# A change to a kernel

A Trainium2 kernel in Tile. Each change is traced through the code before it is run; then its result is given, and at the end why.

## The inputs

From the reference program:

~~~python
kernel_name = 'mk_conv_preact_d2_conv_nchw768_ffd36f'
def setup_inputs(seed: int = 0):
    np.random.seed(seed)
    _w = jnp.asarray
    def _rec_inputs():
        import jax
        import jax.numpy as jnp
        _gk = jax.random.key(seed)
        x = -0.0001538 + 1 * jax.random.normal(jax.random.fold_in(_gk, 1), (8, 768, 32, 32), jnp.float32)
        return x
    x = _rec_inputs()
    def _L0_conv_setup():
        import jax, jax.numpy as jnp
        import numpy as np
        NUM_HEADS = 12
        key = jax.random.key(seed)
        k1, k2, k3 = jax.random.split(key, 3)
        B, C, H, W = (8, 768, 32, 32)
        x = jax.random.normal(k1, (B, C, H, W), dtype=jnp.float32)
        W_qkv = jax.random.normal(k2, (3 * C, C), dtype=jnp.float32) * C ** (-0.5)
        W_proj = jax.random.normal(k3, (C, C), dtype=jnp.float32) * C ** (-0.5)
        b_proj = jnp.zeros((C,), dtype=jnp.float32)
        return {'x': x, 'W_qkv': W_qkv, 'W_proj': W_proj, 'b_proj': b_proj}
    _L0_conv_all = _L0_conv_setup()
    _L0_conv_in = {k: v for k, v in _L0_conv_all.items() if k in ('W_qkv', 'W_proj', 'b_proj', )}
    del _L0_conv_all
    def _L1_conv_setup():
        import jax, jax.numpy as jnp
        import numpy as np
        K = 7
        PAD = K // 2
        EPS = 1e-12
        def _offsets():
            offs = []
            offs += [(i, i) for i in range(K)]
            offs += [(i, K // 2) for i in range(K)]
            offs += [(i, K - 1 - i) for i in range(K)]
            offs += [(K // 2, i) for i in range(K)]
            return offs
        key = jax.random.key(seed)
        k1, k2, k3 = jax.random.split(key, 3)
        B, C, H, W = (8, 768, 64, 64)
        OUT_C = 768
        feature = jax.random.normal(k1, (B, C, H, W), dtype=jnp.float32)
        conv_w = jax.random.normal(k2, (OUT_C, C + 4 * K), dtype=jnp.float32) * 0.02
        conv_b = jax.random.normal(k3, (OUT_C,), dtype=jnp.float32) * 0.02
        return {'feature': feature, 'conv_w': conv_w, 'conv_b': conv_b}
    _L1_conv_all = _L1_conv_setup()
    _L1_conv_in = {k: v for k, v in _L1_conv_all.items() if k in ('conv_w', 'conv_b', )}
    del _L1_conv_all
    return {
        "x": x,
        "L0_conv_W_qkv": _L0_conv_in["W_qkv"],
        "L0_conv_W_proj": _L0_conv_in["W_proj"],
        "L0_conv_b_proj": _L0_conv_in["b_proj"],
        "L1_conv_conv_w": _L1_conv_in["conv_w"],
        "L1_conv_conv_b": _L1_conv_in["conv_b"],
    }
~~~

## The kernel

This version passes the check below.

~~~python
import concourse.bass as bass
import concourse.tile as tile
from concourse import bass_isa, mybir
from concourse._compat import with_exitstack
from concourse.masks import make_identity
F32 = mybir.dt.float32
AF = mybir.ActivationFunctionType
ALU = mybir.AluOpType
AX = mybir.AxisListType
PSUM = bass.MemoryType.PSUM
DRAM = bass.MemoryType.DRAM
P = 128
NB, C, H, W = 8, 768, 32, 32
N = H * W
J = C // P
NH, HD = 12, 64
HP = NH // 2
MT = N // P
HF = N // 2
GN_EPS = 1e-5
NORM_EPS2 = 1e-24
STEP = (33, 32, 31, 1)
PAD = 99
WIN = P + PAD
ROW = PAD + N + PAD
NCORR = 28
NROW = 14
HH = NH // 2
STEPS = 4
AHEAD, LAG = 3, 4
TAIL = 13.0
EXP, SUM, STEP_US = 1.08, 1.28, 1.92
def windows(ap, *dims):
    return bass.AP(tensor=ap.tensor, offset=ap.offset, ap=[list(d) for d in dims])
class Clock:
    def __init__(self):
        self.now, self.count, self.jobs = 0.0, 0, []
        self.act, self.rows, self.poll = 0.0, ([], []), lambda: None
    def after(self, us, job):
        self.count += 1
        self.jobs.append((self.now + us, self.count, job))
    def act_work(self, us, may, job, row=0):
        self.rows[row].append((us, may, job))
    def feed_act(self):
        while self.act <= self.now + 1.0:
            self.poll()
            firsts = [(row, row[0][1]()) for row in self.rows if row]
            can = [(max(at - self.act, 0.0) > 0.3, n) for n, (_, at) in enumerate(firsts) if at is not None]
            if not can:
                return
            row, at = firsts[min(can)[1]]
            us, _, job = row.pop(0)
            self.act = max(self.act, at, self.now - 2.0) + us
            job()
    def pass_time(self, us):
        until = self.now + us
        while True:
            self.feed_act()
            due = min(self.jobs, key=lambda j: j[:2], default=None)
            if due is None or due[0] > until:
                break
            self.jobs.remove(due)
            self.now = max(self.now, due[0])
            due[2]()
        self.now = until
        self.feed_act()
    def settle(self):
        while self.jobs:
            self.pass_time(1.0)
@with_exitstack
def two_layers(ctx, tc, x, wkv, wproj, bproj, wconv, wcorr, bconv, out):
    nc = tc.nc
    def pool(name, bufs, **kw):
        return ctx.enter_context(tc.tile_pool(name=name, bufs=bufs, **kw))
    const = pool("const", 1)
    xnpool = pool("xnpool", 1)
    x1pool = pool("x1pool", 1)
    fpool = pool("fpool", 1)
    vopool = pool("vopool", HP)
    o0pool = pool("o0pool", 1)
    wpool = pool("wpool", 2)
    bcpool = pool("bcpool", 4)
    bkpool = pool("bkpool", 2)
    expool = pool("expool", 2 * AHEAD)
    rdpool = pool("rdpool", 1)
    junkpool = pool("junkpool", 1)
    wk = pool("wk", 3)
    uvpool = pool("uvpool", 1)
    st = pool("st", 1)
    mm = pool("mm", 3, space=PSUM)
    avp = pool("avp", 2, space=PSUM)
    smp = pool("smp", 1, space=PSUM)
    dpool = pool("dpool", 4, space=DRAM)
    dconst = pool("dconst", 1, space=DRAM)
    ctx.enter_context(tc.manual_schedule())
    clock = Clock()
    later = clock
    ready = set()
    def work(shape, name):
        return wk.tile(shape, F32, tag="wk", name=name)
    def psum(shape, name):
        return mm.tile(shape, F32, tag="mm", name=name)
    def small(name):
        return smp.tile([P, 512], F32, tag="sm", name=name)
    xv = x.rearrange("b (p j) n -> b p j n", j=J)
    ov = out.rearrange("b (p j) n -> b p j n", j=J)
    def load(pl, tag, b):
        t = pl.tile([P, J, N], F32, tag=tag, name=f"{tag}{b}")
        for j in range(J):
            nc.sync.dma_start(out=t[:, j, :], in_=xv[b, :, j, :])
        return t
    kinds = {"k": wkv[:, :, 0:C], "v": wkv[:, :, C : 2 * C], "p": wproj, "c": wconv}
    uses = ["k", "v"]
    for b in range(NB + 1):
        uses += ["c"] * (b > 0) + ["k"] * (b + 1 < NB) + ["p"] * (b < NB) + ["v"] * (b + 1 < NB)
    loaded = []
    def load_weights(engine=None):
        if len(loaded) < len(uses):
            kind = uses[len(loaded)]
            w = wpool.tile([P, J * C], F32, tag="w", name=f"w{kind}{len(loaded)}")
            src = kinds[kind]
            if kind in "kv":
                w3 = w.rearrange("p (j c) -> p j c", j=J)
                for j in range(J):
                    (engine or nc.sync).dma_start(out=w3[:, j, :], in_=src[:, j, :])
            else:
                nc.sync.dma_start(out=w.rearrange("p (a i m) -> p a i m", a=J, i=J), in_=src)
            loaded.append((kind, w))
    used = []
    def weights(kind):
        used.append(kind)
        at, w = loaded[len(used) - 1]
        assert at == kind
        return w.rearrange("p (j c) -> p j c", j=J) if kind in "kv" else w.rearrange("p (a i m) -> p a i m", a=J, i=J)
    xn = load(xnpool, "xn", 0)
    load_weights(nc.scalar)
    load_weights(nc.scalar)
    ident = const.tile([P, P], F32, name="ident")
    make_identity(nc, ident)
    group = const.tile([P, P // 4, 4], F32, name="group")
    nc.gpsimd.memset(group, 0.25)
    for base, sign in ((0, 1), (3, -1)):
        nc.gpsimd.affine_select(
            out=group, in_=group, compare_op=ALU.is_ge, fill=0.0, base=base,
            pattern=[[-4 * sign, P // 4], [0, 4]], channel_multiplier=sign,
        )
    group_m = group.rearrange("p g r -> p (g r)")
    mask = const.tile([P, 4, 3], F32, name="mask")
    nc.gpsimd.memset(mask, 1.0)
    for q in range(0, P, W):
        for line, base, cm in ((0, W - 2, -1), (2, -1, 1), (3, W - 2, -1)):
            nc.gpsimd.affine_select(
                out=mask[q : q + W, line, :], in_=mask[q : q + W, line, :], compare_op=ALU.is_ge,
                fill=0.0, base=base, pattern=[[-1, 3]], channel_multiplier=cm,
            )
    mask_m = mask.rearrange("p l j -> p (l j)")
    neghalf = const.tile([P, 4], F32, name="neghalf")
    nc.gpsimd.memset(neghalf, -0.5)
    wcorr_sb = const.tile([P, J, P], F32, name="wcorr_sb")
    nc.gpsimd.memset(wcorr_sb, 0.0)
    cs = const.tile([P, 2, HF], F32, name="cs")
    nc.gpsimd.memset(cs, 0.0)
    bproj_sb = const.tile([P, J], F32, name="bproj_sb")
    bconv_sb = const.tile([P, J], F32, name="bconv_sb")
    nc.sync.dma_start(out=bproj_sb, in_=bproj)
    nc.sync.dma_start(out=bconv_sb, in_=bconv)
    nc.sync.dma_start(out=wcorr_sb[0:NCORR, :, :], in_=wcorr)
    rows = [dconst.tile([NROW, ROW], F32, name=f"rows{i}") for i in range(2)]
    zero = work([NROW, PAD], "zero")
    nc.vector.memset(zero, 0.0)
    for r in rows:
        nc.sync.dma_start(out=r[:, 0:PAD], in_=zero)
        nc.sync.dma_start(out=r[:, PAD + N : ROW], in_=zero)
    def gn_tile(name):
        return st.tile([P, 2 * J, 6], F32, tag="bn", bufs=2, name=name)
    def gn_stats(bn, t, j, hf):
        nc.vector.bn_stats(out=bn[:, 2 * j + hf, :], in_=t[:, j, hf * HF : (hf + 1) * HF])
    class Norm:
        def __init__(self, bn, name):
            self.name = name
            self.mv = st.tile([P, 2], F32, tag="mv", bufs=2, name=f"mv{name}")
            nc.vector.bn_aggr(out=self.mv, in_=bn)
        def means(self):
            name, mv = self.name, self.mv
            pm = small(f"pm{name}")
            nc.tensor.matmul(pm[:, 0:1], lhsT=group_m, rhs=mv[:, 0:1], start=True, stop=True)
            self.mean = st.tile([P, 1], F32, tag="mean", bufs=2, name=f"mean{name}")
            nc.vector.tensor_copy(self.mean, pm[:, 0:1])
            d = st.tile([P, 1], F32, tag="d", name=f"d{name}")
            nc.vector.tensor_tensor(d, mv[:, 0:1], self.mean, ALU.subtract)
            self.e = st.tile([P, 1], F32, tag="e", bufs=2, name=f"e{name}")
            nc.vector.scalar_tensor_tensor(self.e, d, d, mv[:, 1:2], ALU.mult, ALU.add)
        def spreads(self):
            name = self.name
            pv = small(f"pv{name}")
            nc.tensor.matmul(pv[:, 0:1], lhsT=group_m, rhs=self.e, start=True, stop=True)
            ve = st.tile([P, 1], F32, tag="ve", name=f"ve{name}")
            nc.vector.tensor_scalar(ve, pv[:, 0:1], GN_EPS, None, ALU.add)
            self.rstd = st.tile([P, 1], F32, tag="rstd", bufs=2, name=f"rstd{name}")
            nc.gpsimd.tensor_tensor(self.rstd, ve, neghalf[:, 0:1], ALU.pow)
        def apply(self, to, src):
            for j in range(J):
                nc.vector.tensor_scalar(to[:, j, :], src[:, j, :], self.mean, self.rstd, ALU.subtract, ALU.mult)
    def first_norm(b, xn, wait):
        bn = gn_tile(f"bn1_{b}")
        for j in range(J):
            for hf in range(2):
                gn_stats(bn, xn, j, hf)
        norm = Norm(bn, f"a{b}")
        later.after(wait, norm.means)
        later.after(wait + 4.0, norm.spreads)
        def apply():
            norm.apply(xn, xn)
            ready.add(("xn", b))
        later.after(wait + 6.0, apply)
    def head_m2(bn, m2, name):
        d = st.tile([P, MT * HH], F32, tag="hd", name=f"hd{name}")
        s = st.tile([P, MT * HH], F32, tag="hs", name=f"hs{name}")
        nc.vector.tensor_tensor(d, bn[:, :, 1], bn[:, :, 4], ALU.subtract)
        nc.vector.tensor_tensor(s, bn[:, :, 2], bn[:, :, 5], ALU.add)
        nc.vector.tensor_tensor(d, d, d, ALU.mult)
        nc.vector.scalar_tensor_tensor(m2.rearrange("p t h -> p (t h)"), d, float(HD // 4), s, ALU.mult, ALU.add)
    def to_rows(cols, dr, name):
        pt = small(f"pt{name}")
        nc.tensor.transpose(pt[0 : MT * HH, 0:P], cols.rearrange("p t h -> p (t h)"), ident)
        rs = work([MT * HH, P], f"rs{name}")
        nc.vector.tensor_copy(rs, pt[0 : MT * HH, 0:P])
        for t in range(MT):
            nc.sync.dma_start(out=dr[:, t * P : (t + 1) * P], in_=rs[t * HH : (t + 1) * HH, :])
    class Layer0:
        def __init__(self, b, xn, kind):
            self.b, self.xn, self.kind = b, xn, kind
            self.m2, self.dr = [], []
        def group(self, half, t):
            b, kind = self.b, self.kind
            name = f"{kind}{b}_{half}_{t}"
            if half == 0 and t == 0:
                self.w = weights(kind)
            if t == 0:
                self.bn = st.tile([P, MT * HH, 6], F32, tag="hbn", name=f"{kind}bn{b}_{half}")
            ps = psum([P, 384], name)
            for j in range(J):
                nc.tensor.matmul(
                    ps, lhsT=self.xn[:, j, t * P : (t + 1) * P], rhs=self.w[:, j, half * 384 : half * 384 + 384],
                    start=j == 0, stop=j == J - 1,
                )
            self.keep(ps, half, t)
            for h in range(HH):
                nc.vector.bn_stats(out=self.bn[:, t * HH + h, :], in_=ps[:, h * HD : (h + 1) * HD])
            if t == MT - 1:
                m2 = st.tile([P, MT, HH], F32, tag=f"{kind}m2", bufs=4 if kind == "v" else 2, name=f"m2{name}")
                head_m2(self.bn, m2, name)
                self.m2.append(m2)
                self.dr.append(dpool.tile([HH, N], F32, tag=f"{kind}dr", name=f"dr{name}"))
                self.spread(half)
                if half == 1:
                    load_weights()
        def to_dram(self, cols, half):
            to_rows(cols, self.dr[half], f"{self.kind}{self.b}_{half}")
            ready.add((self.kind, self.b, half))
    class Keys(Layer0):
        def __init__(self, b, xn):
            super().__init__(b, xn, "k")
            self.nk = []
        def keep(self, ps, half, t):
            pass
        def spread(self, half):
            b, m2 = self.b, self.m2[half]
            top = st.tile([P, HH], F32, tag="top", name=f"top{b}_{half}")
            nc.vector.tensor_reduce(top, m2.rearrange("p t h -> p h t"), AX.X, ALU.max)
            most = st.tile([P, HH], F32, tag="most", name=f"most{b}_{half}")
            nc.gpsimd.partition_all_reduce(most, top, P, bass_isa.ReduceOp.max)
            nk = st.tile([P, MT, HH], F32, tag="nk", bufs=4, name=f"nk{b}_{half}")
            self.nk.append(nk)
            def scaled():
                for t in range(MT):
                    nc.vector.tensor_tensor(nk[:, t, :], m2[:, t, :], most, ALU.subtract)
                nc.vector.tensor_scalar(nk, nk, HD ** -0.5 / (HD - 1) ** 2, None, ALU.mult)
                later.after(5.0, lambda: self.to_dram(nk, half))
            later.after(2.0, scaled)
    class Values(Layer0):
        def __init__(self, b, xn):
            super().__init__(b, xn, "v")
            self.vt = [vopool.tile([P, MT, 2, HD], F32, tag="vo", name=f"v{b}_{hp}") for hp in range(HP)]
        def keep(self, ps, half, t):
            for i in range(3):
                to = self.vt[3 * half + i][:, t, :, :]
                at = ps[:, i * P : (i + 1) * P].rearrange("p (e d) -> p e d", e=2)
                if half == 0:
                    nc.scalar.copy(to, at)
                else:
                    nc.vector.tensor_copy(to, at)
        def spread(self, half):
            later.after(5.0, lambda: self.to_dram(self.m2[half], half))
    class Pair:
        def __init__(self, b, hp, keys, values, ot):
            half = hp // 3
            self.b, self.hp, self.half, self.vt, self.ot = b, hp, half, values.vt[hp], ot
            self.keys, self.values = keys, values
            self.rows_at = {}
            self.over, self.spread_at = False, None
            self.exs = {}
            self.passes = {"e": 0, "s": 0}
        def heads(self):
            return [(e, 2 * self.hp + e - HH * self.half) for e in range(2)]
        def rows(self, kind):
            pl, of = (bcpool, self.values) if kind == "c" else (bkpool, self.keys)
            out = []
            for e, h in self.heads():
                bc = pl.tile([P, N], F32, tag=f"b{kind}", name=f"b{kind}{self.b}_{self.hp}_{e}")
                nc.sync.dma_start(out=bc, in_=windows(of.dr[self.half][h : h + 1, :], (0, P), (1, N)))
                out.append(bc)
            setattr(self, f"b{kind}", out)
            self.rows_at[kind] = clock.now + 7.0
        def exponentials(self, t):
            self.exs[t] = []
            for e, h in self.heads():
                ex = expool.tile([P, N], F32, tag="ex", name=f"ex{self.b}_{self.hp}_{e}_{t}")
                nc.scalar.activation(ex, self.bc[e], AF.Exp, scale=self.keys.nk[self.half][:, t, h : h + 1])
                self.exs[t].append(ex)
            self.passes["e"] += 1
        def denominators(self, t, e):
            if t == 0 and e == 0:
                self.sums = st.tile([P, 2, MT], F32, tag="sums", bufs=2, name=f"sums{self.b}_{self.hp}")
            h = self.heads()[e][1]
            junk = junkpool.tile([P, N], mybir.dt.bfloat16, tag="junk", name=f"junk{self.b}_{self.hp}_{e}_{t}")
            nc.scalar.activation(
                junk, self.bk[e], AF.Exp, scale=self.values.m2[self.half][:, t, h : h + 1],
                accum_out=self.sums[:, e, t : t + 1],
            )
            self.passes["s"] += e
            if t == MT - 1 and e == 1:
                later.after(max(0.0, clock.act - clock.now) + 0.5, self.invert)
        def products(self, t):
            if t == 0:
                self.av = avp.tile([P, 2, HF], F32, tag="av", name=f"av{self.b}_{self.hp}")
            exs = self.exs.pop(t)
            for hf in range(2):
                for e in range(2):
                    nc.tensor.matmul(
                        self.av[e * HD : (e + 1) * HD, hf, :], lhsT=self.vt[:, t, e, :],
                        rhs=exs[e][:, hf * HF : (hf + 1) * HF], start=t == 0, stop=t == MT - 1,
                    )
            if t == MT - 1:
                self.over = True
                self.try_finish()
        def invert(self):
            self.inv = st.tile([P, 2 * MT], F32, tag="inv", bufs=2, name=f"inv{self.b}_{self.hp}")
            nc.vector.reciprocal(self.inv, self.sums.rearrange("p e t -> p (e t)"))
            later.after(4.0, self.spread)
        def spread(self):
            b, hp = self.b, self.hp
            self.spread_at = clock.now
            self.try_finish()
            pt = small(f"it{b}_{hp}")
            nc.tensor.transpose(pt[0 : 2 * MT, 0:P], self.inv, ident)
            row = work([2 * MT, P], f"ir{b}_{hp}")
            nc.vector.tensor_copy(row, pt[0 : 2 * MT, 0:P])
            dr = dpool.tile([2 * MT, P], F32, tag="inv", name=f"di{b}_{hp}")
            nc.sync.dma_start(out=dr, in_=row)
            self.rd = rdpool.tile([P, N], F32, tag="rd", name=f"rd{b}_{hp}")
            for e in range(2):
                nc.sync.dma_start(
                    out=self.rd[e * HD : (e + 1) * HD, :], in_=windows(dr[e * MT : e * MT + 1, :], (0, HD), (1, N))
                )
        def try_finish(self):
            if self.over and self.spread_at is not None:
                later.after(max(STEP_US + 1.0, self.spread_at + 6.5 - clock.now), self.finish)
        def finish(self):
            for hf in range(2):
                at = slice(hf * HF, (hf + 1) * HF)
                nc.vector.tensor_tensor(self.ot[:, at], self.av[:, hf, :], self.rd[:, at], ALU.mult)
            ready.add(("ot", self.b, self.hp))
    class Attention:
        def __init__(self, b, keys, values, ots):
            self.b = b
            self.pairs = [Pair(b, hp, keys, values, ots[hp]) for hp in range(HP)]
            self.made = self.done = self.summed = 0
            clock.poll = self.load_rows
            for pair in self.pairs:
                for t in range(MT):
                    self.exp_work(pair, t)
                    self.sum_work(pair, t)
        def sum_work(self, pair, t):
            for e in range(2):
                clock.act_work(
                    SUM, lambda: pair.rows_at.get("k"), lambda e=e: self.denominators(pair, t, e), 1
                )
        def denominators(self, pair, t, e):
            pair.denominators(t, e)
            self.summed += e
        def exp_work(self, pair, t):
            def may():
                if "c" not in pair.rows_at or self.made - self.done >= AHEAD or self.made - self.summed > LAG:
                    return None
                return max(pair.rows_at["c"], clock.now if self.made - self.done == AHEAD - 1 else 0.0)
            def job():
                pair.exponentials(t)
                self.made += 1
                self.exp_at = clock.act
            clock.act_work(2 * EXP, may, job)
        def load_rows(self):
            for hp, pair in enumerate(self.pairs):
                of = pair.values
                for kind, back, letter, count in (("c", 2, "v", "e"), ("k", 1, "k", "s")):
                    free = hp < back or self.pairs[hp - back].passes[count] == MT
                    if kind not in pair.rows_at and free and (letter, self.b, pair.half) in ready:
                        pair.rows(kind)
        def over(self):
            return self.done == HP * MT
        def can_run(self):
            return self.made >= self.done + AHEAD and self.exp_at <= clock.now + 1.0
        def run(self):
            hp, t0 = divmod(self.done, MT)
            for t in range(t0, t0 + STEPS):
                while t not in self.pairs[hp].exs:
                    clock.pass_time(0.25)
                self.pairs[hp].products(t)
                self.done += 1
                clock.pass_time(STEP_US)
    class Project:
        def __init__(self, b, ots, x1):
            self.b, self.ots, self.x1 = b, ots, x1
            self.bn = gn_tile(f"bn2_{b}")
        def start(self, n):
            hf, i = n // J, n % J
            if n == 0:
                self.w, self.ps = weights("p"), {}
            self.ps[n] = psum([P, HF], f"pr{self.b}_{n}")
            for hp in range(HP - 1):
                self.product(n, hp)
        def product(self, n, hp):
            hf, i = n // J, n % J
            nc.tensor.matmul(
                self.ps[n], lhsT=self.w[:, hp, i, :], rhs=self.ots[hp][:, hf * HF : (hf + 1) * HF],
                start=hp == 0, stop=hp == HP - 1,
            )
        def end(self, n):
            hf, i = n // J, n % J
            self.product(n, HP - 1)
            to = self.x1[:, i, hf * HF : (hf + 1) * HF]
            nc.vector.scalar_tensor_tensor(to, self.ps.pop(n), bproj_sb[:, i : i + 1], to, ALU.add, ALU.add)
            gn_stats(self.bn, self.x1, i, hf)
            if n == 2 * J - 1:
                load_weights()
    class Corr:
        def __init__(self, b, f):
            self.b, self.f = b, f
        def gram(self, t):
            b, f = self.b, self.f
            if t % 4 == 0:
                self.dd = st.tile([P, 4, NROW - 1], F32, tag="dd", bufs=2, name=f"dd{b}_{t}")
            n = min(WIN, N - t * P)
            ps = psum([P, WIN], f"gr{b}_{t}")
            for j in range(J):
                nc.tensor.matmul(
                    ps[:, :n], lhsT=f[:, j, t * P : (t + 1) * P], rhs=f[:, j, t * P : t * P + n],
                    start=j == 0, stop=j == J - 1,
                )
            if n < WIN:
                nc.vector.memset(ps[:, n:WIN], 0.0)
            for k, o in enumerate([0] + [s * j for s in STEP for j in (1, 2, 3)]):
                sc = st.tile([P, P], F32, tag="sc", name=f"sc{b}_{t}_{k}")
                nc.vector.tensor_tensor_reduce(
                    out=sc, in0=ps[:, o : o + P], in1=ident, scale=1.0, scalar=0.0,
                    op0=ALU.mult, op1=ALU.add, accum_out=self.dd[:, t % 4, k : k + 1],
                )
            if t % 4 == 3:
                self.scale(t // 4, self.dd)
        def scale(self, hf, dd):
            b = self.b
            m = st.tile([P, 4], F32, tag="m", name=f"m{b}_{hf}")
            nc.vector.tensor_scalar(m, dd[:, :, 0], NORM_EPS2, None, ALU.max)
            rn = st.tile([P, 4], F32, tag="rn", name=f"rn{b}_{hf}")
            nc.gpsimd.tensor_tensor(rn, m, neghalf, ALU.pow)
            def columns():
                dn = st.tile([P, 4, NROW], F32, tag="dn", bufs=2, name=f"dn{b}_{hf}")
                nc.vector.tensor_copy(dn[:, :, 0], rn)
                nc.vector.tensor_tensor(dn[:, :, 13], dd[:, :, 0], rn, ALU.mult)
                for q in range(4):
                    nc.vector.scalar_tensor_tensor(
                        dn[:, q, 1:13], dd[:, q, 1:13], rn[:, q : q + 1], mask_m, ALU.mult, ALU.mult
                    )
                later.after(5.0, lambda: to_dram(dn))
            def to_dram(dn):
                pt = small(f"ct{b}_{hf}")
                nc.tensor.transpose(pt[0 : 4 * NROW, 0:P], dn.rearrange("p q r -> p (q r)"), ident)
                cr = work([4 * NROW, P], f"cr{b}_{hf}")
                nc.vector.tensor_copy(cr, pt[0 : 4 * NROW, 0:P])
                for q in range(4):
                    at = PAD + hf * HF + q * P
                    nc.sync.dma_start(out=rows[b % 2][:, at : at + P], in_=cr[q * NROW : (q + 1) * NROW, :])
                if hf == 1:
                    self.gather()
            later.after(2.5, columns)
        def gather(self, hf=0):
            b, r = self.b, rows[self.b % 2]
            at = PAD + hf * HF
            u = cs[0:NCORR, hf, :]
            v = uvpool.tile([NCORR, HF], F32, tag="uv", name=f"v{b}_{hf}")
            nc.sync.dma_start(out=u[0:12, :], in_=r[1:13, at : at + HF])
            nc.sync.dma_start(out=v[12:28, :], in_=windows(r[0:1, at:], (0, 16), (1, HF)))
            nc.sync.dma_start(out=u[24:28, :], in_=windows(r[13:14, at:], (0, 4), (1, HF)))
            for line, s in enumerate(STEP):
                k = 3 * line
                nc.sync.dma_start(out=v[k : k + 3, :], in_=windows(r[0:1, at + s :], (s, 3), (1, HF)))
                nc.sync.dma_start(
                    out=u[12 + k : 15 + k, :], in_=windows(r[1 + k : 2 + k, at - s :], (ROW - s, 3), (1, HF))
                )
            def product():
                nc.vector.tensor_tensor(u, u, v, ALU.mult)
                ready.add(("cs", b, hf))
                if hf == 0:
                    self.gather(1)
            later.after(6.0, product)
    class Conv:
        def __init__(self, b, f, x1, after):
            self.b, self.f, self.x1, self.after = b, f, x1, after
            self.parts = {(n, part) for n in range(2 * J) for part in "fc"}
        def corr(self, ps, n, start):
            nc.tensor.matmul(ps, lhsT=wcorr_sb[:, n % J, :], rhs=cs[:, n // J, :], start=start, stop=True)
        def group(self, n):
            hf, i = n // J, n % J
            at = slice(hf * HF, (hf + 1) * HF)
            joined = ("cs", self.b, hf) in ready
            if n == 0:
                self.w = weights("c")
            ps = psum([P, HF], f"cv{self.b}_{n}")
            for j in range(J):
                nc.tensor.matmul(
                    ps, lhsT=self.w[:, j, i, :], rhs=self.f[:, j, at], start=j == 0, stop=j == J - 1 and not joined
                )
            if joined:
                self.corr(ps, n, False)
            to = self.x1[:, i, at]
            nc.vector.scalar_tensor_tensor(to, ps, bconv_sb[:, i : i + 1], to, ALU.add, ALU.add)
            self.done(n, "fc" if joined else "f")
            if n == 2 * J - 1:
                load_weights()
            return None if joined else (0.9, ("cs", self.b, hf), lambda: self.late(n))
        def late(self, n):
            hf, i = n // J, n % J
            ps = psum([P, HF], f"cc{self.b}_{n}")
            self.corr(ps, n, True)
            to = self.x1[:, i, hf * HF : (hf + 1) * HF]
            nc.vector.tensor_tensor(to, ps, to, ALU.add)
            self.done(n, "c")
        def done(self, n, parts):
            hf = n // J
            self.parts -= {(n, part) for part in parts}
            if not any(m // J == hf for m, _ in self.parts):
                at = slice(hf * HF, (hf + 1) * HF)
                nc.sync.dma_start(out=ov[self.b, :, :, at], in_=self.x1[:, :, at])
            if not self.parts:
                later.after(12.0, self.after)
    def always(unit):
        return lambda: unit() and None
    def layer0_units(of, halves, gate=None):
        return [(3.9, gate, always(lambda half=half, t=t: of.group(half, t))) for half in halves for t in range(MT)]
    def layer1_units(b, f, x1, after):
        corr, conv = Corr(b, f), Conv(b, f, x1, after)
        out = []
        for n in range(2 * J):
            if n < MT:
                out.append((2.4, None, always(lambda t=n: corr.gram(t))))
            out.append((5.2, None, lambda n=n: conv.group(n)))
        return out
    def do(unit):
        more = unit[2]()
        clock.pass_time(unit[0])
        return [more] if more else []
    def pick(rest, last):
        can = [n for n, r in enumerate(rest) if r[1] is None or r[1] in ready]
        other = [n for n in can if rest[n][0] > 1.0 or last > 1.0]
        return rest.pop((other or can)[0]) if can else None
    def work_off(rest, attention=None):
        last = 9.0
        while rest or (attention and not attention.over()):
            if attention and not attention.over():
                clock.feed_act()
                if attention.can_run():
                    attention.run()
                    last = 9.0
                    continue
                if sum(r[0] for r in rest) <= TAIL:
                    clock.pass_time(0.5)
                    continue
            unit = pick(rest, last)
            if unit is None:
                clock.pass_time(0.5)
            else:
                last = unit[0]
                rest[:0] = do(unit)
    first_norm(0, xn, 1.0)
    clock.settle()
    x1s = [load(x1pool, "x1", 0)]
    keys, values = Keys(0, xn), Values(0, xn)
    first = layer0_units(keys, (0,)) + layer0_units(values, (0,))
    work_off(first)
    f = None
    for b in range(NB + 1):
        rest, attention = [], None
        if b == 0:
            rest += layer0_units(keys, (1,))
        if b < NB:
            ots = [o0pool.tile([P, N], F32, tag="o0", name=f"o0_{b}")]
            ots += [values.vt[hp].rearrange("p t r d -> p (t r d)") for hp in range(HP - 1)]
            rest += layer0_units(values, (1,))
            attention = Attention(b, keys, values, ots)
        if b:
            rest += layer1_units(b - 1, f, x1, (lambda b=b: x1s.append(load(x1pool, "x1", b))) if b < NB else bool)
        if b + 1 < NB:
            def next_image(b=b):
                t = load(xnpool, "xn", b + 1)
                next_keys.xn = t
                clock.after(14.0, lambda: first_norm(b + 1, t, 10.0))
            next_keys = Keys(b + 1, None)
            last = next(n for n, r in enumerate(rest) if n + 1 == MT * (1 + (b == 0)))
            us, gate, unit = rest[last]
            rest[last] = (us, gate, always(lambda unit=unit: (unit(), next_image())))
            rest += layer0_units(next_keys, (0, 1), ("xn", b + 1))
        work_off(rest, attention)
        if b < NB:
            while len(x1s) <= b:
                clock.pass_time(0.5)
            x1 = x1s[b]
            project = Project(b, ots, x1)
            for n in range(3):
                project.start(n)
                clock.pass_time(4.3)
            while ("ot", b, HP - 1) not in ready:
                clock.pass_time(0.5)
            for n in range(2 * J):
                if n > 2:
                    project.start(n)
                project.end(n)
                clock.pass_time(5.2 if n > 2 else 0.9)
            norm = Norm(project.bn, f"b{b}")
            later.after(3.0, norm.means)
            later.after(6.0, norm.spreads)
            f = fpool.tile([P, J, N], F32, tag="f", name=f"f{b}")
            later.after(8.0, lambda: norm.apply(f, x1))
            if b + 1 < NB:
                keys, values = next_keys, Values(b + 1, xn=next_keys.xn)
                work_off(layer0_units(values, (0,)))
            else:
                clock.settle()
    clock.settle()
def kernel(**inputs):
    import numpy as _np
    import concourse.bacc as _bacc
    from concourse.bass_utils import run_bass_kernel_spmd as _run
    a = {k: _np.asarray(v) for k, v in inputs.items()}
    lines, ahead = range(4), range(1, 4)
    order = [7 * l + 3 + j for l in lines for j in ahead]
    order += [7 * l + 3 - j for l in lines for j in ahead]
    order += [7 * l + 3 for l in lines]
    w = a["L1_conv_conv_w"]
    arrays = {
        "x": a["x"].reshape(NB, C, N),
        "wkv": a["L0_conv_W_qkv"][C:].T.reshape(P, J, 2 * C),
        "wproj": a["L0_conv_W_proj"].reshape(P, J, HP, P).transpose(3, 2, 1, 0),
        "bproj": a["L0_conv_b_proj"].reshape(P, J),
        "wconv": w[:, :C].reshape(P, J, P, J).transpose(2, 3, 1, 0),
        "wcorr": w[:, C:][:, order].reshape(P, J, NCORR).transpose(2, 1, 0),
        "bconv": a["L1_conv_conv_b"].reshape(P, J),
    }
    arrays = {f"in_{k}_dram": _np.ascontiguousarray(v) for k, v in arrays.items()}
    nc = _bacc.Bacc("TRN2", target_bir_lowering=False, num_devices=1)
    args = [
        nc.dram_tensor(k, v.shape, mybir.dt.from_np(v.dtype), kind="ExternalInput").ap() for k, v in arrays.items()
    ]
    args.append(nc.dram_tensor("out_0_dram", (NB, C, N), F32, kind="ExternalOutput").ap())
    with tile.TileContext(nc) as tc:
        two_layers(tc, *args)
    r = _run(nc, [arrays], core_ids=[0])
    return r.results[0]["out_0_dram"].reshape(NB, C, H, W)
~~~

## The check

Each version is built for the chip and then run in the instruction-level simulator with its race detector on. The run must end, and the outputs must be finite and agree with the reference within bounds. A version can fail by a data race, a semaphore race, a deadlock, NaN or inf, wrong values, a read of memory that it has not written, or a refusal by the build. The simulator fills memory that was never written with NaN and refuses most reads of bytes that still belong to an earlier tile. Tile gives a tile its slot at its first write; tiles of one tag take their slots in the order in which the code first writes them, while other ready work may be reordered; a deadlock over slots is found when the kernel is built. The race detector takes semaphore waits and drains, with what follows from them, as order. Queue order serves between TensorE's matmuls and transposes, except in the row-tile case below; on another engine it does not order a compute instruction's write after an earlier compute instruction's read, whatever the distance. It also counts as data races, when nothing orders them, two engines on one PSUM bank and 32-partition quadrant, reads included; two matmuls from different row tiles of one tiling mode into one bank and quadrant; and two Pool instructions in which different Q7 cores both read or both write the same 16 partitions, the cores being counted from each operand's start partition. A wait on an engine's compute instruction covers its earlier compute instructions. Most reads of SBUF or PSUM bytes last written under another tensor's name are refused, padding included.

## Change 1, to the kernel above

~~~diff
--- before.py
+++ after.py
@@ -25,9 +25,11 @@
 ROW = PAD + N + PAD
 NCORR = 28
 NROW = 14
+RG, RW = 3, 32
 HH = NH // 2
 STEPS = 4
 AHEAD, LAG = 3, 4
+SUMMED = 2
 TAIL = 13.0
 EXP, SUM, STEP_US = 1.08, 1.28, 1.92
 def windows(ap, *dims):
@@ -104,10 +106,10 @@
         return smp.tile([P, 512], F32, tag="sm", name=name)
     xv = x.rearrange("b (p j) n -> b p j n", j=J)
     ov = out.rearrange("b (p j) n -> b p j n", j=J)
-    def load(pl, tag, b):
+    def load(pl, tag, b, engines=(nc.sync,)):
         t = pl.tile([P, J, N], F32, tag=tag, name=f"{tag}{b}")
         for j in range(J):
-            nc.sync.dma_start(out=t[:, j, :], in_=xv[b, :, j, :])
+            engines[j % len(engines)].dma_start(out=t[:, j, :], in_=xv[b, :, j, :])
         return t
     kinds = {"k": wkv[:, :, 0:C], "v": wkv[:, :, C : 2 * C], "p": wproj, "c": wconv}
     uses = ["k", "v"]
@@ -132,7 +134,7 @@
         at, w = loaded[len(used) - 1]
         assert at == kind
         return w.rearrange("p (j c) -> p j c", j=J) if kind in "kv" else w.rearrange("p (a i m) -> p a i m", a=J, i=J)
-    xn = load(xnpool, "xn", 0)
+    xn = load(xnpool, "xn", 0, (nc.sync, nc.scalar))
     load_weights(nc.scalar)
     load_weights(nc.scalar)
     ident = const.tile([P, P], F32, name="ident")
@@ -154,17 +156,20 @@
                 fill=0.0, base=base, pattern=[[-1, 3]], channel_multiplier=cm,
             )
     mask_m = mask.rearrange("p l j -> p (l j)")
+    ones = const.tile([P, HD], F32, name="ones")
+    nc.gpsimd.memset(ones, 1.0)
     neghalf = const.tile([P, 4], F32, name="neghalf")
     nc.gpsimd.memset(neghalf, -0.5)
-    wcorr_sb = const.tile([P, J, P], F32, name="wcorr_sb")
+    wcorr_sb = const.tile([RG * RW, J, P], F32, name="wcorr_sb")
     nc.gpsimd.memset(wcorr_sb, 0.0)
-    cs = const.tile([P, 2, HF], F32, name="cs")
+    cs = const.tile([RG * RW, 2, HF], F32, name="cs")
     nc.gpsimd.memset(cs, 0.0)
     bproj_sb = const.tile([P, J], F32, name="bproj_sb")
     bconv_sb = const.tile([P, J], F32, name="bconv_sb")
     nc.sync.dma_start(out=bproj_sb, in_=bproj)
     nc.sync.dma_start(out=bconv_sb, in_=bconv)
-    nc.sync.dma_start(out=wcorr_sb[0:NCORR, :, :], in_=wcorr)
+    for r in range(RG):
+        nc.sync.dma_start(out=wcorr_sb[r * RW : r * RW + NCORR, :, :], in_=wcorr)
     rows = [dconst.tile([NROW, ROW], F32, name=f"rows{i}") for i in range(2)]
     zero = work([NROW, PAD], "zero")
     nc.vector.memset(zero, 0.0)
@@ -297,6 +302,7 @@
             half = hp // 3
             self.b, self.hp, self.half, self.vt, self.ot = b, hp, half, values.vt[hp], ot
             self.keys, self.values = keys, values
+            self.summed = b in (0, NB - 1) and hp >= SUMMED
             self.rows_at = {}
             self.over, self.spread_at = False, None
             self.exs = {}
@@ -341,13 +347,34 @@
                         self.av[e * HD : (e + 1) * HD, hf, :], lhsT=self.vt[:, t, e, :],
                         rhs=exs[e][:, hf * HF : (hf + 1) * HF], start=t == 0, stop=t == MT - 1,
                     )
-            if t == MT - 1:
+            if self.summed:
+                if t == 0:
+                    self.acc = [bkpool.tile([P, N], F32, tag="bk", name=f"acc{self.b}_{self.hp}_{e}") for e in range(2)]
+                for acc, ex in zip(self.acc, exs):
+                    if t == 0:
+                        nc.vector.tensor_copy(acc, ex)
+                    else:
+                        nc.vector.tensor_tensor(acc, acc, ex, ALU.add)
+                if t == MT - 1:
+                    later.after(6.0, self.sum_up)
+            elif t == MT - 1:
                 self.over = True
                 self.try_finish()
+        def sum_up(self):
+            self.rd = rdpool.tile([P, N], F32, tag="rd", name=f"rd{self.b}_{self.hp}")
+            for hf in range(2):
+                at = slice(hf * HF, (hf + 1) * HF)
+                den = psum([P, HF], f"den{self.b}_{self.hp}_{hf}")
+                for e in range(2):
+                    nc.tensor.matmul(
+                        den[e * HD : (e + 1) * HD, :], lhsT=ones, rhs=self.acc[e][:, at], start=True, stop=True
+                    )
+                nc.vector.reciprocal(self.rd[:, at], den)
+            later.after(3.0, self.finish)
         def invert(self):
             self.inv = st.tile([P, 2 * MT], F32, tag="inv", bufs=2, name=f"inv{self.b}_{self.hp}")
             nc.vector.reciprocal(self.inv, self.sums.rearrange("p e t -> p (e t)"))
-            later.after(4.0, self.spread)
+            later.after(4.0 if self.hp == HP - 1 else 7.0, self.spread)
         def spread(self):
             b, hp = self.b, self.hp
             self.spread_at = clock.now
@@ -383,9 +410,14 @@
                     self.sum_work(pair, t)
         def sum_work(self, pair, t):
             for e in range(2):
+                if pair.summed:
+                    clock.act_work(0.0, lambda: 0.0, lambda e=e: self.skip(e), 1)
+                    continue
                 clock.act_work(
                     SUM, lambda: pair.rows_at.get("k"), lambda e=e: self.denominators(pair, t, e), 1
                 )
+        def skip(self, e):
+            self.summed += e
         def denominators(self, pair, t, e):
             pair.denominators(t, e)
             self.summed += e
@@ -402,7 +434,7 @@
         def load_rows(self):
             for hp, pair in enumerate(self.pairs):
                 of = pair.values
-                for kind, back, letter, count in (("c", 2, "v", "e"), ("k", 1, "k", "s")):
+                for kind, back, letter, count in (("c", 2, "v", "e"), ("k", 1, "k", "s"))[: 1 if pair.summed else 2]:
                     free = hp < back or self.pairs[hp - back].passes[count] == MT
                     if kind not in pair.rows_at and free and (letter, self.b, pair.half) in ready:
                         pair.rows(kind)
@@ -474,7 +506,7 @@
             rn = st.tile([P, 4], F32, tag="rn", name=f"rn{b}_{hf}")
             nc.gpsimd.tensor_tensor(rn, m, neghalf, ALU.pow)
             def columns():
-                dn = st.tile([P, 4, NROW], F32, tag="dn", bufs=2, name=f"dn{b}_{hf}")
+                dn = st.tile([P, 4, NROW], F32, tag="dn", name=f"dn{b}_{hf}")
                 nc.vector.tensor_copy(dn[:, :, 0], rn)
                 nc.vector.tensor_tensor(dn[:, :, 13], dd[:, :, 0], rn, ALU.mult)
                 for q in range(4):
@@ -509,7 +541,9 @@
                 )
             def product():
                 nc.vector.tensor_tensor(u, u, v, ALU.mult)
-                ready.add(("cs", b, hf))
+                for r in range(1, RG):
+                    nc.sync.dma_start(out=cs[r * RW : r * RW + NCORR, hf, :], in_=u)
+                later.after(4.0, lambda: ready.add(("cs", b, hf)))
                 if hf == 0:
                     self.gather(1)
             later.after(6.0, product)
@@ -517,39 +551,39 @@
         def __init__(self, b, f, x1, after):
             self.b, self.f, self.x1, self.after = b, f, x1, after
             self.parts = {(n, part) for n in range(2 * J) for part in "fc"}
-        def corr(self, ps, n, start):
-            nc.tensor.matmul(ps, lhsT=wcorr_sb[:, n % J, :], rhs=cs[:, n // J, :], start=start, stop=True)
         def group(self, n):
             hf, i = n // J, n % J
             at = slice(hf * HF, (hf + 1) * HF)
-            joined = ("cs", self.b, hf) in ready
             if n == 0:
                 self.w = weights("c")
             ps = psum([P, HF], f"cv{self.b}_{n}")
             for j in range(J):
-                nc.tensor.matmul(
-                    ps, lhsT=self.w[:, j, i, :], rhs=self.f[:, j, at], start=j == 0, stop=j == J - 1 and not joined
-                )
-            if joined:
-                self.corr(ps, n, False)
+                nc.tensor.matmul(ps, lhsT=self.w[:, j, i, :], rhs=self.f[:, j, at], start=j == 0, stop=j == J - 1)
             to = self.x1[:, i, at]
             nc.vector.scalar_tensor_tensor(to, ps, bconv_sb[:, i : i + 1], to, ALU.add, ALU.add)
-            self.done(n, "fc" if joined else "f")
+            self.done(n, "f")
             if n == 2 * J - 1:
                 load_weights()
-            return None if joined else (0.9, ("cs", self.b, hf), lambda: self.late(n))
-        def late(self, n):
+        def corr(self, n):
             hf, i = n // J, n % J
-            ps = psum([P, HF], f"cc{self.b}_{n}")
-            self.corr(ps, n, True)
-            to = self.x1[:, i, hf * HF : (hf + 1) * HF]
-            nc.vector.tensor_tensor(to, ps, to, ALU.add)
-            self.done(n, "c")
+            pss = [psum([P, HF], f"cc{self.b}_{n}_{r}") for r in range(RG)]
+            for r, ps in enumerate(pss):
+                nc.tensor.matmul(
+                    ps, lhsT=wcorr_sb[r * RW : (r + 1) * RW, i + r, :], rhs=cs[r * RW : (r + 1) * RW, hf, :],
+                    start=True, stop=True, tile_position=(r * RW, 0),
+                )
+            for r, ps in enumerate(pss):
+                to = self.x1[:, i + r, hf * HF : (hf + 1) * HF]
+                nc.vector.tensor_tensor(to, ps, to, ALU.add)
+                self.done(n + r, "c")
         def done(self, n, parts):
             hf = n // J
             self.parts -= {(n, part) for part in parts}
-            if not any(m // J == hf for m, _ in self.parts):
-                at = slice(hf * HF, (hf + 1) * HF)
+            at = slice(hf * HF, (hf + 1) * HF)
+            if self.b == NB - 1:
+                if not any(m == n for m, _ in self.parts):
+                    nc.sync.dma_start(out=ov[self.b, :, n % J, at], in_=self.x1[:, n % J, at])
+            elif not any(m // J == hf for m, _ in self.parts):
                 nc.sync.dma_start(out=ov[self.b, :, :, at], in_=self.x1[:, :, at])
             if not self.parts:
                 later.after(12.0, self.after)
@@ -563,15 +597,15 @@
         for n in range(2 * J):
             if n < MT:
                 out.append((2.4, None, always(lambda t=n: corr.gram(t))))
-            out.append((5.2, None, lambda n=n: conv.group(n)))
-        return out
+            out.append((5.2, None, always(lambda n=n: conv.group(n))))
+        return [(1.5, ("cs", b, n // J), always(lambda n=n: conv.corr(n))) for n in range(0, 2 * J, RG)] + out
     def do(unit):
         more = unit[2]()
         clock.pass_time(unit[0])
         return [more] if more else []
     def pick(rest, last):
         can = [n for n, r in enumerate(rest) if r[1] is None or r[1] in ready]
-        other = [n for n in can if rest[n][0] > 1.0 or last > 1.0]
+        other = [n for n in can if rest[n][0] > 2.0 or last > 2.0]
         return rest.pop((other or can)[0]) if can else None
     def work_off(rest, attention=None):
         last = 9.0
@@ -608,7 +642,7 @@
             rest += layer0_units(values, (1,))
             attention = Attention(b, keys, values, ots)
         if b:
-            rest += layer1_units(b - 1, f, x1, (lambda b=b: x1s.append(load(x1pool, "x1", b))) if b < NB else bool)
+            rest += layer1_units(b - 1, f, x1, (lambda b=b: x1s.append(load(x1pool, "x1", b))) if b + 1 < NB else bool)
         if b + 1 < NB:
             def next_image(b=b):
                 t = load(xnpool, "xn", b + 1)
@@ -619,6 +653,9 @@
             us, gate, unit = rest[last]
             rest[last] = (us, gate, always(lambda unit=unit: (unit(), next_image())))
             rest += layer0_units(next_keys, (0, 1), ("xn", b + 1))
+        elif b < NB:
+            us, gate, unit = rest[MT - 1]
+            rest[MT - 1] = (us, gate, always(lambda unit=unit: (unit(), x1s.append(load(xnpool, "xn", b)))))
         work_off(rest, attention)
         if b < NB:
             while len(x1s) <= b:
~~~

### Trace

1. Hunks in order.
 - Constants `RG, RW = 3, 32` and `SUMMED = 2`.
 - `load` spreads DMAs over given engines; image 0 uses sync and scalar.
 - New `ones` [128,64]; `wcorr_sb` and `cs` shrink to 96 partitions; `wcorr` is loaded three times.
 - `Pair.summed` holds for images 0 and 7, pairs 2 to 5.
 - `products` accumulates `acc` in tag "bk" (2 slots); `sum_up` uses tag "mm" (3 banks) and "rd" (1 slot). The `invert` delay becomes 7.0 except for the last pair.
 - `sum_work` skips summed pairs, and `load_rows` skips only their "k" rows.
 - `dn` goes from two buffers to one.
 - `product` copies `u` to partitions 32 and 64 by DMA.
 - Conv correction becomes three row-tiled matmuls in four gated units.
 - The last image is stored channel by channel, and its `x1` comes from `xnpool`.

2. Space. Pools outside const and st:
 - xn, x1, f and vo take 4×24576 = 98304. o0 takes 4096, w 36864, bc 16384, bk 8192, ex 24576, rd 4096, junk 2048, wk 1536 and uv 2048. The sum is 198144 bytes.
 - const, with small tiles rounded to 32: 512+512+64+256+32+3072+4096+32+32 = 8608.
 - st: 576 (bn), 1152 (hbn), 1152 (m2), 384 (hd, hs), 768 (nk), 448 (dd), 224 (dn), 512 (sc), 256 (sums, inv) and about 448 of small columns, near 5920.
 - The total is near 212672 against about 212,800 usable. It fits by under 200 bytes. `ones` adds 256 and `dn` gives back 224.

3. Does one `dn` suffice? Half 0 writes it in `columns`, and `to_dram` reads it 5.0 us later. Half 1 comes four grams and their interleaved conv groups later, past those 5 us. Closed.

4. Row tiles. For n=0, 3, 6, 9, `i` is 0 or 3, so `i + r` stays within 0..5 and hf is 0 or 1. Operands start at partitions 0, 32 and 64 with 32 rows, and `tile_position=(r * RW, 0)` agrees with that start, as the Trainium skill requires on its TensorE page. Rows 28..31 of each group: `memset(wcorr_sb, 0.0)` and `memset(cs, 0.0)` cover all 96 partitions and the DMAs write only 28. No NaN enters.

5. Do row tiles share a bank? `pss` takes three "mm" tiles, which are three banks with three slots. An earlier bank user was emptied by a VectorE read, on which the slot depends. The PSUM page's collision rule for row tiles is therefore met. Three matmuls need all three slots at once, but earlier evacuations already stand ahead on VectorE. Closed.

6. `cs` copies. `nc.sync.dma_start(out=cs[r * RW : ...], in_=u)` reads after the multiply and writes other partitions; Tile tracks the access. The 4.0 us gate only places work. The next image's gather follows after `work_off` has emptied `rest`, so all corr units precede it.

7. Conv order. corr and group both add into `x1`; addition permits either order. `parts` loses (n,"f") and (n,"c") once each, so each store follows both. For image 7, `done(n, ...)` stores channel `n % J` after both. Each is stored once.

8. Last x1. For b=7, `rest[MT - 1]` is index 7, the last values unit of half 1 and the last reader of xn7. The new load follows it. `b + 1 < NB` stops image 6's callback from loading too, so `x1s` gets exactly index 7. The name "xn7" is used twice, but the load rewrites the whole tile before a read. Values tiles and `gather`'s `v{b}_{hf}` already share names in the passing version.

9. Denominator meaning. `ex` is indexed [key, query], so `acc` summed over t and then over partitions through `ones` gives the key sum, spread over 64 rows. `den` halves lie in different quadrants with full K, in the layout of `av`. `rd` is fully written by two reciprocals. Values agree with the former denominators.

10. `rd` slot. Pair 1's `finish` comes about 14 us after its last denominators. Pair 2's `sum_up` comes at least 8×1.92 + 6 us after its first product. The old reader is therefore queued first.

11. Is pair 3's `acc` first written before pair 2's `sum_up` reads the old one? Products(23) schedules `sum_up` at +6.0. Products 24, 25 and 26 may come at +1.92, +3.84 and +5.76, and 27 at +7.68. VectorE's copy then waits for the `den` matmuls. Those stand on TensorE behind products 24..26, whose ex tiles fit six slots, and ahead of 27. The two "mm" slots were evacuated earlier. The wait resolves across queues without a cycle.

12. Pair 2's `acc` against pair 1's bk rows is tighter. Products(16) needs made ≥ 19, and made 19 needs summed ≥ 14, so denominators for index 15 may still be to come. If exponentials(19) stands on ScalarE before them, it wants ex slots of step 16. Those wait for the `acc` copy, which waits for index 15's read of bk: a cycle if queues stay in code order.

13. Does the clock place it so? exponentials(19) needs done ≥ 17 and summed ≥ 15. With `made - done == AHEAD - 1`, its time is `clock.now`, so sums go first when ScalarE trails by over 0.3 us. While exponentials(19) waits for done=17, a 3.9 us unit feeds about three half sums. Starting from 14.5, index 15 is finished in time; starting from 14, one half is left. The exact phase needs the whole clock run. Whether `manual_schedule` keeps ScalarE's order past a blocked slot is not printed, and default Tile lets other ready work go ahead. The suspicion remains possible, not shown.

14. Skips: `clock.act_work(0.0, lambda: 0.0, ...)` costs no time, follows pair 1's sums in row 1, and raises `summed`, so LAG cannot block for ever.

15. Weighing. Values, tiling, zero padding and space close. The riskiest new access is the first write of `acc` into "bk" at pair 2, closed only if index 15's denominators precede exponentials(19), or if the schedule lets them pass. The favoured forecast is a pass, with a build-time slot deadlock as the main alternative.

Verdict before the run: it passes the check (chance of passing: 60 in 100).

### Result

The version deadlocked.

~~~text
DeadlockException: Deadlock detected!
Tile acc0_2_1_1056 (needed by I-1058, InstTensorCopy from kernel.py::355) is waiting for a slot of tag 'bk' of pool 'bkpool' (bufs=2); all of that tag's slots are held by acc0_2_0_1055, bk0_1_1_806.
Tile ex0_2_1_3_1077 (needed by I-1078, InstActivation from kernel.py::325) is waiting for a slot of tag 'ex' of pool 'expool' (bufs=6); all of that tag's slots are held by ex0_2_0_1_983, ex0_2_0_2_1009, ex0_2_0_3_1075, ex0_2_1_0_953, ex0_2_1_1_985, ex0_2_1_2_1011.
If the tiles on a line above must be live at the same time, raise bufs= for their tag or give some of them another tag.
  line 711, in kernel: with tile.TileContext(nc) as tc:
~~~

## Trying a fix

Steps 12 and 13 found this cycle. `acc0_2_1` needs the slot of `bk0_1_1`, whose last denominators stand behind `ex0_2_1_3` (step 19); that needs a slot held by ex tiles such as `ex0_2_1_0`, which `acc0_2_1` must read. Exponentials 19 must require `summed` 16.

~~~diff
--- before.py
+++ after.py
@@ -424,5 +424,6 @@
         def exp_work(self, pair, t):
             def may():
-                if "c" not in pair.rows_at or self.made - self.done >= AHEAD or self.made - self.summed > LAG:
+                lag = LAG - 1 if pair.summed else LAG
+                if "c" not in pair.rows_at or self.made - self.done >= AHEAD or self.made - self.summed > lag:
                     return None
                 return max(pair.rows_at["c"], clock.now if self.made - self.done == AHEAD - 1 else 0.0)
~~~

At `made` 19 the limit of 3 demands `summed` 16, so index 15's denominators precede exponentials 19 on ScalarE and free both bk slots. Row 1 needs no later exponentials, so the gate opens; later skips lift the count. Space is unchanged. Pair 1's `finish` still falls roughly two microseconds before pair 2's `sum_up`, at rough count. A second cycle around pair 3's `acc`, or a small PSUM tile, remains the main risk; a pass is favoured. Chance of passing: 72 in 100.

The patched version passed the check.

The pass confirms that the tighter limit removes the slot cycle and that pairs 3 to 5 bring no second one here; the patched version was not run on a chip. The patch cures the fault. It gives up a little slack between exponentials and sums: indices 16 to 18 also need one more summed step than before, though index 19 is what needed it. The margin before pair 2's `sum_up` was not measured.

## Why change 1 failed

Under `manual_schedule()` ScalarE kept its code order at a blocked slot; this rule comes from the code and the message. In the version before the change, the next owner of a "bk" slot came only from `rows("k")`, which `load_rows` held, for every pair but an image's first, until the earlier pair had `passes[count] == MT`. `products` takes `acc` from the same tag with no such gate.

On a chip. The build stops while the instructions are being ordered, so no program exists and nothing reaches a chip.

The trace in hindsight. Step 12 built the right cycle, down to the indices. Step 13 then set it aside: "The exact phase needs the whole clock run", and "default Tile lets other ready work go ahead". The printed line `ctx.enter_context(tc.manual_schedule())` spoke against leaning on the default.

The bound alone was enough to weight the fault higher: `self.made - self.summed > LAG` with `LAG` 4 admits summed 15 at made 19. Step 13's own case, "starting from 14, one half is left", is a state in which the cycle closes. Step 15 still favoured a pass.

Step 10 miscounts: products(16) to products(23) is seven steps, so 7×1.92 + 6 = 19.44 us, not 8×1.92 + 6. The patched version met no deadlock over "rd", so its order held there. Step 11's finding for pair 3 also agrees with that pass.

To carry over. When a change takes a tile from a tag whose reuse was gated by a count of issued readers, check that the new first write passes the same gate. If a lag bound still lets the old tile's last reader be issued behind work that needs the new write, treat the cycle as the forecast under `manual_schedule()`, unless the order that the clock gives is shown to keep it open.
